# A change to a kernel

A Trainium2 kernel in raw Bass. Each change is traced through the code before it is run; then its result is given, and at the end why.

## The kernel

This version passes the check below. Parts that the changes do not touch are left out, as marked.

~~~python
import numpy as np
import concourse.bass as bass
from concourse import mybir
FP32 = mybir.dt.float32
BF16 = mybir.dt.bfloat16
ALU = mybir.AluOpType
ACT = mybir.ActivationFunctionType
AX = mybir.AxisListType
ENG = mybir.EngineType
P = 128
B, S, D = 2, 1024, 128
T = B * S
NT = T // P
TPB = S // P
BANK = 512
NC = T // BANK
# ... lines 17 to 19 left out
H, HD = 16, 8
NEG = 10000.0
EPS = 1e-5
TOPK_EPS = 1e-9
SHARED = 0.1
# ... lines 25 to 30 stand in the diff
FIRST_HEAD = [(12, 0), (8, 4)]
LONG, SHORT = 0, 1
SHORT_REST = [64, 96]
STEPS = 4
NEAR_KEYS = 3 * P - min(SHORT_REST)
# ... lines 36 to 57 left out
def blocks_of(L):
    return (L + 1) * NT + E - 1
def groups_of(L):
    n = blocks_of(L)
    return [range(g, min(g + GROUP, n)) for g in range(0, n, GROUP)]
class Signal:
    def __init__(self, nc, name, step=1):
        self.sem = nc.alloc_semaphore(name)
        self.n = 0
        self.base = 0
        self.step = step
    def by(self, instruction):
        self.n += self.step
        instruction.then_inc(self.sem, self.step)
        return self.n
    def at(self, k):
        return self.base + k * self.step
# ... lines 75 to 95 left out
def build(nc, a, out):
# ... lines 97 to 104 left out
    ident = sb("ident", [P, P])
# ... lines 106 to 147 left out
    before = sb("before", [P, P], BF16)
# ... lines 149 to 160 left out
    routed_x = [nc.dram_tensor(f"routed_x{L}", [blocks_of(L) * P, D], FP32).ap() for L in range(2)]
    routed_y = [nc.dram_tensor(f"routed_y{L}", [blocks_of(L) * P, D], FP32).ap() for L in range(2)]
    rows = sb("rows", [P, 2, GROUP, D])
    rowsT = sb("rowsT", [P, 2, BANK])
    hidden = sb("hidden", [P, 3, FJ, P])
    y_rows = sb("y_rows", [P, 2, GROUP, D])
# ... lines 167 to 206 left out
    banks = [psum[:, n * BANK:(n + 1) * BANK] for n in range(8)]
    pairs = [psum[:, n * BANK:(n + 2) * BANK] for n in (2, 4, 0)]
    turned = psum[:, 6 * BANK:8 * BANK]
    def sig(name):
        return Signal(nc, name)
    def dma(name):
        return Signal(nc, name, 16)
    eps_made, ident_made, const_made, mask_made, zeros_made, counting_made, ones_made, pads_made = map(sig, (
        "eps_made", "ident_made", "const_made", "mask_made", "zeros_made", "counting_made", "ones_made", "pads_made"))
    x_in = [dma(f"x_in{c}") for c in range(NC)]
    ids_in, biases_in, guard_in, shared_in, stored_out = map(dma, ("ids_in", "biases_in", "guard_in", "shared_in", "stored_out"))
    qk_in, v_in, v_biases_in = dma("qk_in"), dma("v_in"), dma("v_biases_in")
    weights_in = [dma(f"weights_in{L}") for L in range(2)]
# ... lines 220 to 226 stand in the diff
    dve_step, act_step, pool_step = sig("dve_step"), sig("act_step"), sig("pool_step")
    moments, std_made, normed, flipped, xnT_made = map(sig, ("moments", "std_made", "normed", "flipped", "xnT_made"))
    shifted, normed_act = sig("shifted"), sig("normed_act")
    bq0_ready, bq1_ready = sig("bq0_ready"), sig("bq1_ready")
    qk_multiplied, qk_made, v_multiplied, v_added, v_made = map(sig, (
        "qk_multiplied", "qk_made", "v_multiplied", "v_added", "v_made"))
    scored, max_made, exped, probs_flipped, probsT_made, valued, y_made, attn_multiplied, attn_read, attn_made = map(sig, (
        "scored", "max_made", "exped", "probs_flipped", "probsT_made", "valued", "y_made", "attn_multiplied",
# ... lines 235 to 242 stand in the diff
        "squared", "summed", "norms_read", "norms_flipped", "flag_made"))
    tops_made = sig("tops_made")
    v1_multiplied, v1_made, keys_made = sig("v1_multiplied"), sig("v1_made"), sig("keys_made")
    searched, found_read, rows_placed = map(sig, ("searched", "found_read", "rows_placed"))
    shared_up, shared_hidden, shared_down, shared_read = map(sig, ("shared_up", "shared_hidden", "shared_down", "shared_read"))
    s_done, p_made, pv_done, heads_read, merged_made, projected = map(sig, (
        "s_done", "p_made", "pv_done", "heads_read", "merged_made", "projected"))
    every = [tops_made, eps_made, ident_made, const_made, mask_made, zeros_made, counting_made, ones_made, pads_made, ids_in, biases_in,
# ... lines 251 to 262 stand in the diff
        return slice(4 * c, 4 * c + 4)
    def cols(c):
        return slice(c * BANK, (c + 1) * BANK)
    def over_experts(col):
        return col[:, :].unsqueeze(2).to_broadcast([P, NT, E])
    def bias_of(L, i):
        return bvo[:, L, i, :].unsqueeze(1).to_broadcast([P, 4, D])
# ... lines 270 to 275 stand in the diff
    def projections_general():
        return [("q", c, half) for c in range(NC) for half in range(2)]
    def keys_of_step(A, b, half, j):
        if A.general:
            return kp_general[:, half, j // TPB, j % TPB * P:(j % TPB + 1) * P]
# ... lines 281 to 287 left out
    def in_values(values, parity, lo, hi):
        return values.rearrange("p (r q i) -> p r q i", q=2, i=SLOT)[:, :, parity, lo:hi]
# ... lines 290 to 309 left out
    BEHIND_AT = [{sum(tiles[0:i]): i for i in range(1, TPB) if tiles[i] > 0} for tiles in BEHIND_TILES]
# ... lines 311 to 317 left out
    def pool_scatter(L, parts, pace):
        for k in parts:
            gpsimd.wait_ge(placed.sem, placed.at(L + k + 1))
            for t in range(NT):
                pace(k * NT + t)
                scattered[L].by(gpsimd.indirect_dma_start(
                    out=routed_x[L][:, :], out_offset=bass.IndirectOffsetOnAxis(ap=slots_u[k][:, t:t + 1], axis=0),
                    in_=xn[:, t, :], in_offset=None))
    def pool_gather(L, k, tiles, n0, target, signal, pace):
        for i, t in enumerate(tiles):
# ... lines 328 to 331 left out
    def pool_keys(b):
        gpsimd.wait_ge(weights_in[1].sem, weights_in[1].at(N_WEIGHTS[1]))
# ... lines 334 to 336 left out
    def pool(A):
        eps_made.by(gpsimd.memset(eps[:, :], EPS))
        t = pool_step.by(gpsimd.memset(ident[:, :], 0.0))
        gpsimd.wait_ge(pool_step.sem, t)
        ident_made.by(gpsimd.affine_select(
            out=ident[:, :], in_=ident[:, :], compare_op=ALU.not_equal, fill=1.0, base=0,
# ... lines 343 to 375 left out
        gpsimd.wait_ge(normed.sem, normed.at(NC - 1))
        gpsimd.wait_ge(normed_act.sem, normed_act.at(1))
        gpsimd.wait_ge(zeroed[0].sem, zeroed[0].at(len(groups_of(0))))
        pool_scatter(0, [0], lambda n: pool_after_rows(0, n))
        gpsimd.wait_ge(xnT_made.sem, xnT_made.at(NC))
        gpsimd.wait_ge(scattered[0].sem, scattered[0].at(NT))
        for i in range(2):
            gpsimd.wait_ge(y_stored[i].sem, y_stored[i].at(loads_before[1][i]))
        for c in range(NC):
            pool_gather(0, 0, range(4 * c, 4 * c + 4), 4 * c, xn, picked[c], lambda n: pool_after_rows(1, n))
        gpsimd.wait_ge(normed.sem, normed.at(2 * NC - 1))
        gpsimd.wait_ge(zeroed[1].sem, zeroed[1].at(len(groups_of(1))))
        if not A.general:
            pool_keys(0)
            pool_keys(1)
# ... lines 391 to 394 left out
        if A.general:
# ... lines 396 to 398 left out
            for half in range(2):
                for parity in range(2):
                    t = pads_made.by(gpsimd.memset(
                        sums_at[:, half, parity * TPB:(parity + 1) * TPB, :, parity * SLOT + HD], 1.0))
            gpsimd.wait_ge(pads_made.sem, t)
        gpsimd.wait_ge(scattered[1].sem, scattered[1].at(2 * NT))
        for i in range(2):
            gpsimd.wait_ge(y_stored[i].sem, y_stored[i].at(loads_before[1][i] + len(groups_of(1)[i::2])))
        for c in range(NC):
            for k in range(2):
                pool_gather(1, k, range(4 * c, 4 * c + 4), 8 * c + 4 * k, (picked1, xn)[k], picked_of[c][k],
                            no_pace if A.general else pool_after_step)
        if A.general:
            yield
            for _ in range(2 * B - 1):
                yield
    def sp_weights0():
        ld = weights_in[0]
# ... lines 417 to 420 left out
    def sp_layer1():
        ld = weights_in[1]
# ... lines 423 to 435 left out
        for i, name in enumerate(("bv", "bo")):
# ... lines 437 to 444 left out
        yield from sp_zero(1)
    def sp_experts(L):
        experts_in[L].by(sync.dma_start(w1_all[:, :, :], a[f"L{L}_W1"].rearrange("e d f -> d e f")))
        experts_in[L].by(sync.dma_start(w2_all[:, :, :, :].rearrange("p e j d -> p (e j) d"),
                                        a[f"L{L}_W2"].rearrange("e (j p) d -> p (e j) d", p=P)))
    def sp_zero(L):
        for group in groups_of(L):
            m = len(group)
            zeroed[L].by(sync.dma_start(
                routed_x[L][group[0] * P:(group[0] + m) * P, :].rearrange("(k p) d -> p k d", p=P),
                zeros[:, :].unsqueeze(1).to_broadcast([P, m, D])))
            yield
    def sp_routed(L, beside):
        groups = groups_of(L)
# ... lines 459 to 468 stand in the diff
        for g in range(len(groups)):
            if g + 2 < len(groups):
                load_rows(g + 2)
            for _ in range(3):
                next(beside, None)
            b0, m = groups[g][0], len(groups[g])
            sync.wait_ge(y_read.sem, y_read.at(blocks_before[L] + groups[g][-1] + 1))
            y_stored[g % 2].by(sync.dma_start(
                routed_y[L][b0 * P:(b0 + m) * P, :].rearrange("(k p) d -> p k d", p=P), y_rows[:, g % 2, 0:m, :]))
    def sp(A):
        x_dram = a["L0_attn_x"].rearrange("b (t p) d -> p (b t) d", p=P)
        for c in range(NC):
            x_in[c].by(sync.dma_start(x[:, part(c), :], x_dram[:, part(c), :]))
        ids_in.by(sync.dma_start(ids[:, :, :], a["ids"]))
        sync.wait_ge(zeros_made.sem, zeros_made.at(1))
        for _ in sp_zero(0):
# ... lines 485 to 489 left out
        for _ in later:
# ... lines 491 to 495 left out
        sync.wait_ge(down_done.sem, down_done.at(blocks_of(0)))
# ... lines 497 to 501 left out
        if A.general:
            for _ in range(2 * B + 1):
# ... lines 504 to 506 left out
        if in_parts(A, NC - 1):
            pieces[-1:] = [slice(NT - 4, NT - 2), slice(NT - 2, NT)]
        for n, tiles in enumerate(pieces):
# ... lines 510 to 512 left out
    def keep_busy(n):
        for _ in range(n):
            tensor.transpose(banks[7][:, 0:P], ident[:, :], ident[:, :])
    def pe_flip_xn(c, bank):
        for k in range(4):
            last = tensor.transpose(bank[:, k * P:(k + 1) * P], xn[:, 4 * c + k, :], ident[:, :])
# ... lines 519 to 524 left out
    def pe_counts(L, bank):
        n = E * NT
        flat = chosen[:, :, :].rearrange("p e t -> p (e t)")
        tensor.wait_ge(counting_made.sem, counting_made.at(2))
        tensor.wait_ge(ones_made.sem, ones_made.at(2))
        tensor.wait_ge(centred.sem, centred.at(L + 1))
# ... lines 531 to 555 stand in the diff
            for j in range(FJ):
                last = tensor.matmul(banks[2 + b % 2][:, j * P:(j + 1) * P], w1_block[:, b % 2, j * P:(j + 1) * P],
                                     rowsT[:, g % 2, k * P:(k + 1) * P], start=True, stop=True)
            up_done.by(last)
        def down(b):
            if b >= 4:
                tensor.wait_ge(y_read.sem, y_read.at(b0 + b - 3))
            tensor.wait_ge(hidden_made.sem, hidden_made.at(b0 + b + 1))
            for j in range(FJ):
                last = tensor.matmul(banks[4 + b % 4][:, 0:D], hidden[:, b % 3, j, :],
# ... lines 566 to 581 stand in the diff
            if b == n_blocks - 1:
                yield
            down(b)
    def halves(A, t):
        return [0, GROUP] if t % TPB >= TPB - 2 else [0]
    def halves_before(A, t):
        return sum(len(halves(A, i)) for i in range(t))
    def pe_l0_attention(A, b, beside):
# ... lines 590 to 599 left out
        def flip_probs(t):
# ... lines 601 to 603 left out
            for j in range(A.key_tiles(t - first)):
                if j in halves(A, t)[1:]:
                    probs_flipped.by(last)
                last = tensor.transpose(turned[:, j * P:(j + 1) * P], probs[:, t % 2, j * P:(j + 1) * P], ident[:, :])
            probs_flipped.by(last)
        def value(t):
# ... lines 610 to 612 left out
            for j in range(n):
                if j in halves(A, t):
                    tensor.wait_ge(probsT_made.sem, probsT_made.at(halves_before(A, t) + halves(A, t).index(j) + 1))
# ... lines 616 to 640 left out
    def pe_projections(A, jobs, n0, b):
        sums = [0 if b == 0 else 4]
        def sum_squares(behind):
            while sums[0] < behind:
# ... lines 645 to 647 left out
                if at < 4:
                    c, half = of * CPB + at // 2, at % 2
                    tensor.wait_ge(squared.sem, squared.at(4 * of + at + 1))
                    kind, window = 1 + half, slice(48, 80)
                else:
                    c = of * CPB + 5 - at
                    tensor.wait_ge(proj_read.sem, proj_read.at(8 * of + at + 3))
                    kind, window = 0, slice(32, 64)
                summed.by(tensor.matmul(banks[7][32 * c:32 * c + 32, :], sum_heads[:, kind, window], squares[:, i % N_SQUARES, :],
                                        start=(at == 0 or at == 2), stop=(at >= 4), tile_position=(0, 32 * c)))
        for k, (kind, c, half) in enumerate(jobs):
# ... lines 659 to 667 left out
            else:
                k0, w = piece_of(A, c, 0)
                pe_near(A, bank, c, half, k0, w)
# ... lines 671 to 685 left out
    def pe_near(A, bank, b, half, k0, w):
        if not A.general:
            proj_done.by(tensor.matmul(bank[:, 0:w], wk1[:, half, :], xnT[:, b * S + k0:b * S + k0 + w], start=True, stop=True))
            return
        tensor.matmul(bank[:, 0:w], wk1[:, half, :], xnT[:, b * S + k0:b * S + k0 + w], start=True, stop=False)
        proj_done.by(tensor.matmul(bank[:, 0:w], key_lhs[:, half, :], key_rhs[:, k0:k0 + w], start=False, stop=True))
# ... lines 692 to 709 left out
    def pe_search(A, step, taken):
        kind, at, piece = step
        b = at // TPB
        k = taken[0]
        if kind == "place":
# ... lines 715 to 718 left out
            for half in range(2):
                for m in range(4):
                    last = tensor.transpose(pairs[k % 3][:, half * BANK + m * P:half * BANK + (m + 1) * P],
                                            max_rows[:, m, half, :], ident[:, :])
# ... lines 723 to 729 left out
        for half in range(2):
            keys = keys_searched(A, b, half, piece)
            for r in range(QUADS):
                pair = pairs[(k + r // 2) % 3]
                lo = r % 2 * BANK + half * 2 * P
                rows_ = slice(32 * r, 32 * r + 32)
                last = tensor.matmul(pair[:, lo:lo + 2 * P].rearrange("p (q k) -> p q k", q=2),
# ... lines 737 to 753 left out
        if k == 3:
            shared_down.by(last)
    def search_of_tile(A, n):
        if A.general:
            return []
# ... lines 759 to 765 stand in the diff
            tensor.wait_ge(pads_made.sem, pads_made.at(N_PADS))
            tensor.wait_ge(proj_read.sem, proj_read.at(8 * B))
            tensor.wait_ge(v1_made.sem, v1_made.at(1))
        for n in range(NT):
            pe_shared_up(n)
            if n == 1 and not A.general:
                tensor.wait_ge(norms_read.sem, norms_read.at(1))
                tensor.transpose(banks[7][0:1, 0:P], norms[:, :], ident[:, :])
                tensor.wait_ge(tops_made.sem, tops_made.at(1))
                norms_flipped.by(tensor.matmul(banks[7][0:1, P:P + 1], tops0[:, 0:1], tops0[:, 1:2], start=True, stop=True))
                tensor.wait_ge(v1_made.sem, v1_made.at(B))
            if n == NT - 1:
                pe_shared_down(n - 4)
            for step in search_of_tile(A, n):
                pe_search(A, step, taken)
            if n == 4 and not A.general:
                tensor.wait_ge(flag_made.sem, flag_made.at(1))
                yield
            if 4 <= n < NT - 1:
                pe_shared_down(n - 4)
# ... lines 786 to 792 stand in the diff
        c_first = batches[0] * CPB
        c_last = (batches[-1] + 1) * CPB - 1
        def scores(s, step):
            c, half, j = step
# ... lines 797 to 799 left out
            for r in range(QUADS):
                rows_ = slice(32 * r, 32 * r + 32)
# ... lines 802 to 832 left out
        for s, step in enumerate(steps):
# ... lines 834 to 843 left out
        for _ in range(KEEPING):
            tensor.transpose(banks[4][:, 0:P], ident[:, :], ident[:, :])
# ... lines 846 to 850 left out
    def taken_by_tile(A, n):
        steps = A.search_steps(range(B))
        return sum(2 if step[0] == "tile" else 1 for step in steps[:steps.index(("tile", n, 0)) + 1])
    def search_taken(A, rounds):
        return sum(2 if step[0] == "tile" else 1 for batches in A.rounds()[0:rounds] for step in A.search_steps(batches))
    def pe(A):
# ... lines 857 to 872 left out
        def flip0(c):
            if c == ACT_CHUNK:
                tensor.wait_ge(normed_act.sem, normed_act.at(1))
# ... lines 876 to 880 left out
        tensor.wait_ge(qk_in.sem, qk_in.at(2))
        project_qk0(0)
        flip0(1)
        tensor.wait_ge(v_in.sem, v_in.at(2))
# ... lines 885 to 896 left out
        def free_of_counts():
            tensor.wait_ge(counts_read.sem, counts_read.at(1))
            tensor.wait_ge(v_made.sem, v_made.at(NC))
            tensor.wait_ge(weights_in[0].sem, weights_in[0].at(N_WEIGHTS[0]))
        def free_of_attention():
# ... lines 902 to 911 stand in the diff
        def flips(*chunks):
            for c in chunks:
                tensor.wait_ge(normed.sem, normed.at(NC + c))
                pe_flip_xn(c, banks[(2, 4, 5, 1)[c]])
        pe_l0_attention(A, 1, {})
        tensor.wait_ge(weights_in[1].sem, weights_in[1].at(N_WEIGHTS[1]))
# ... lines 918 to 928 left out
        next(jobs)
        next(jobs)
        pe_logits(0, banks[0])
        next(jobs)
        pe_logits(1, banks[0])
        next(jobs)
        if not A.general:
            next(jobs)
            next(jobs)
        flips(2)
        if not A.general:
            next(jobs)
            next(jobs)
# ... lines 942 to 948 left out
        next(jobs)
        tensor.wait_ge(attn_read.sem, attn_read.at(NT))
        flips(3)
        next(jobs)
        tensor.wait_ge(xnT_made.sem, xnT_made.at(NC + 4))
        pe_logits(3, banks[0])
        for _ in range(2):
            next(jobs)
        pe_counts(1, banks[1])
        for _ in jobs:
# ... lines 959 to 962 left out
        tensor.wait_ge(counts_read.sem, counts_read.at(2))
        def free_of_search():
            if not A.general:
                tensor.wait_ge(found_read.sem, found_read.at(search_taken(A, 1)))
            tensor.wait_ge(shared_read.sem, shared_read.at(NC))
# ... lines 968 to 980 stand in the diff
            return
        end_of_routed()
        yield
        taken = [0]
# ... lines 985 to 1011 left out
    def act_routed(L, func):
        b0 = blocks_before[L]
        scalar.wait_ge(weights_in[L].sem, weights_in[L].at(N_WEIGHTS[L]))
        scalar.wait_ge(named.sem, named.at(L + 1))
        for b in range(blocks_of(L)):
            e = nc.values_load(block_expert[L][0:1, b:b + 1], engines=[ENG.Activation], min_val=0, max_val=E - 1)
            if b >= 3:
                scalar.wait_ge(down_done.sem, down_done.at(b0 + b - 2))
            scalar.wait_ge(up_done.sem, up_done.at(b0 + b + 1))
# ... lines 1021 to 1023 left out
            hidden_made.by(last)
    def act_l0_attention(A, b, beside):
# ... lines 1026 to 1034 left out
        for t in range(first, first + TPB):
# ... lines 1036 to 1039 left out
            for i in range(len(starts) - 1):
                piece = slice(starts[i], starts[i + 1])
# ... lines 1042 to 1051 left out
    def act_tanh0(c):
        scalar.wait_ge(picked[c].sem, picked[c].at(4))
        tanh_made.by(scalar.activation(ffn[:, part(c), :], xn[:, part(c), :], ACT.Tanh, scale=0.5))
    def act_projections(A, jobs, n0, i0):
        i = i0
        for k, (kind, c, half) in enumerate(jobs):
# ... lines 1058 to 1067 left out
            elif kind == "q":
# ... lines 1069 to 1073 left out
                if i >= N_SQUARES:
                    scalar.wait_ge(summed.sem, summed.at(SUMS.index(i - N_SQUARES) + 1))
# ... lines 1076 to 1078 left out
            else:
# ... lines 1080 to 1083 left out
                if i >= N_SQUARES:
                    scalar.wait_ge(summed.sem, summed.at(SUMS.index(i - N_SQUARES) + 1))
# ... lines 1086 to 1088 left out
    def act_keys_general(half, piece, bank):
        part_ = slice(piece * BANK, (piece + 1) * BANK)
# ... lines 1091 to 1101 left out
    def act_heads(A, batches, beside):
        s0 = steps_before(A, batches[0])
        for s in range(sum(len(A.steps(b)) for b in batches)):
# ... lines 1105 to 1113 left out
    def act(A):
# ... lines 1115 to 1117 left out
        for i, name in enumerate(("Wq", "Wk")):
            qk_in.by(scalar.dma_start(wqko0[:, i, :], a[f"L0_attn_{name}"]))
        for i, name in enumerate(("bq", "bk")):
            biases_in.by(scalar.dma_start(bqk0[:, i:i + 1], a[f"L0_attn_{name}"].rearrange("(p o) -> p o", o=1)))
        v_in.by(scalar.dma_start(wvr0[:, 0:D], a["L0_attn_Wv"]))
# ... lines 1123 to 1135 left out
        def normalise0(c):
            scalar.wait_ge(shifted.sem, shifted.at(1))
            for t in range(4 * c, 4 * c + 4):
                last = scalar.activation(xn[:, t, :], x[:, t, :], ACT.Identity, bias=shift[:, t % 4:t % 4 + 1], scale=rstd[:, t:t + 1])
            normed_act.by(last)
        act_root(0, 0)
        v_in.by(scalar.dma_start(wvr0[:, D:D + E], a["L0_router"]))
        v_biases_in.by(scalar.dma_start(bvr0[:, D:D + E], a["L0_ffn_br"].partition_broadcast(P)))
        v_biases_in.by(scalar.dma_start(bvr0[:, 0:D], a["L0_attn_bv"].partition_broadcast(P)))
# ... lines 1145 to 1172 left out
        scalar.wait_ge(weights_in[1].sem, weights_in[1].at(N_WEIGHTS[1]))
# ... lines 1174 to 1179 left out
        for _ in range(3):
            next(jobs)
        act_root(NC + 2, 2)
        next(jobs)
        act_tanh0(3)
        if not A.general:
            next(jobs)
            next(jobs)
        copies(2)
        for _ in jobs:
# ... lines 1190 to 1195 left out
        next(jobs)
        copies(3)
        for _ in jobs:
# ... lines 1199 to 1209 left out
        def exp_logits():
            scalar.wait_ge(centred.sem, centred.at(3))
            exped_logits.by(scalar.activation(logits[:, :, :], logits[:, :, :], ACT.Exp))
            exped_logits.by(scalar.activation(top2[:, :], top2[:, :], ACT.Exp))
# ... lines 1214 to 1244 left out
        last = dve_step.by(vector.reciprocal(rstd[:, part(c)], std[:, part(c)]))
# ... lines 1246 to 1250 left out
        last = dve_step.by(vector.tensor_reduce(top[:, :], values[:, :, :], AX.X, ALU.max))
        yield
        vector.wait_ge(dve_step.sem, last)
        last = dve_step.by(vector.tensor_tensor(work[:, :, :], values[:, :, :], over_experts(top), ALU.is_equal))
        vector.wait_ge(dve_step.sem, last)
        last = dve_step.by(vector.tensor_tensor(
            work[:, :, :], work[:, :, :], first_rank[:, :].unsqueeze(1).to_broadcast([P, NT, E]), ALU.mult))
        vector.wait_ge(dve_step.sem, last)
        yield
        last = dve_step.by(vector.tensor_reduce(top_rank[:, :], work[:, :, :], AX.X, ALU.max))
        vector.wait_ge(dve_step.sem, last)
        last = dve_step.by(vector.tensor_tensor(onehot[:, :, :], work[:, :, :], over_experts(top_rank), ALU.is_equal))
        vector.wait_ge(dve_step.sem, last)
    def dve_dispatch(L, bank):
        n_blocks = blocks_of(L)
        as_et = [hot[k][:, :, :].rearrange("p t e -> p e t") for k in range(L + 1)]
        if L == 0:
            vector.wait_ge(ids_in.sem, ids_in.at(1))
            centred.by(vector.tensor_copy(chosen[:, :, :], as_et[0]))
        else:
            centred.by(vector.tensor_tensor(chosen[:, :, :], as_et[0], as_et[1], ALU.add))
# ... lines 1272 to 1275 left out
        vector.wait_ge(counted.sem, counted.at(L + 1))
        last = dve_step.by(vector.tensor_tensor_scan(
            upto[:, :, :].rearrange("p e t -> p (e t)"), ones_f[:, :], in_tile, 0.0, ALU.mult, ALU.add))
        vector.wait_ge(dve_step.sem, last)
        vector.tensor_copy(cum[:, 1:E + 1], upto[:, :, NT - 1])
        last = counts_read.by(vector.tensor_tensor(
            place[:, :, :], bank[:, 0:n].rearrange("p (e t) -> p e t", t=NT), upto[:, :, :], ALU.add))
        yield
        vector.wait_ge(counts_read.sem, last)
        last = dve_step.by(vector.tensor_tensor(count[:, 1:E + 1], cum[:, 1:E + 1], cum[:, 0:E], ALU.subtract))
        vector.wait_ge(dve_step.sem, last)
        last = dve_step.by(vector.tensor_tensor(
            over[:, :, :], count[:, 1:E + 1].unsqueeze(2).to_broadcast([P, E, NT]),
            ids[:, 1, 0:NT].unsqueeze(1).to_broadcast([P, E, NT]), ALU.is_gt))
        yield
        vector.wait_ge(dve_step.sem, last)
        last = dve_step.by(vector.tensor_reduce(n_blk[:, 1:E + 1], over[:, :, :], AX.X, ALU.add))
        vector.wait_ge(dve_step.sem, last)
        last = dve_step.by(vector.tensor_tensor_scan(end[:, 1:E + 1], ones_f[:, 0:E], n_blk[:, 1:E + 1], 0.0, ALU.mult, ALU.add))
        vector.wait_ge(dve_step.sem, last)
        last = dve_step.by(vector.scalar_tensor_tensor(out=base[:, 0:E], in0=end[:, 0:E], scalar=float(P), in1=cum[:, 0:E],
                                                       op0=ALU.mult, op1=ALU.subtract))
        yield
        vector.wait_ge(dve_step.sem, last)
        last = dve_step.by(vector.tensor_tensor(
            place[:, :, :], place[:, :, :], base[:, 0:E].unsqueeze(2).to_broadcast([P, E, NT]), ALU.add))
        for k, o in enumerate(as_et):
# ... lines 1303 to 1306 left out
            with nc.allow_low_precision(reason="whole numbers of one row each"):
                last = placed.by(vector.tensor_reduce(slots_u[k][:, :], product[:, :, :].rearrange("p e t -> p t e"), AX.X, ALU.add))
            vector.wait_ge(placed.sem, last)
            last = dve_step.n
        yield
        last = dve_step.by(vector.tensor_tensor(
            past[:, 0:n_blocks, :], end[0:1, 1:E + 1].unsqueeze(1).to_broadcast([1, n_blocks, E]),
            ids[0:1, 0, 0:n_blocks].unsqueeze(2).to_broadcast([1, n_blocks, E]), ALU.is_le))
        vector.wait_ge(dve_step.sem, last)
        last = dve_step.by(vector.tensor_reduce(block_f[:, 0:n_blocks], past[:, 0:n_blocks, :], AX.X, ALU.add))
        vector.wait_ge(dve_step.sem, last)
        named.by(vector.tensor_scalar(block_expert[L][:, 0:n_blocks], block_f[:, 0:n_blocks], float(E - 1), None, ALU.min))
    def dve_route_top_one():
# ... lines 1320 to 1323 left out
        yield from dve_one_hot(v_logits[:, :, D:D + E], hot[0], top1)
        yield from dve_dispatch(0, banks[1])
    def dve_route_top_two():
# ... lines 1327 to 1330 left out
        yield from dve_one_hot(logits, hot[0], top1)
        last = dve_step.by(vector.scalar_tensor_tensor(out=rest[:, :, :], in0=hot[0][:, :, :], scalar=-3.0e38,
                                                       in1=logits[:, :, :], op0=ALU.mult, op1=ALU.add))
        vector.wait_ge(dve_step.sem, last)
        yield from dve_one_hot(rest, hot[1], top2)
        yield from dve_dispatch(1, banks[1])
        yield
        vector.tensor_tensor(logits[:, :, :], logits[:, :, :], over_experts(top1), ALU.subtract)
        centred.by(vector.tensor_tensor(top2[:, :], top2[:, :], top1[:, :], ALU.subtract))
    def dve_weights():
        vector.wait_ge(exped_logits.sem, exped_logits.at(2))
        last = dve_step.by(vector.tensor_reduce(top1[:, :], logits[:, :, :], AX.X, ALU.add))
        vector.wait_ge(dve_step.sem, last)
        last = dve_step.by(vector.scalar_tensor_tensor(out=top_rank[:, :], in0=top1[:, :], scalar=TOPK_EPS, in1=top2[:, :],
                                                       op0=ALU.mult, op1=ALU.add))
        vector.wait_ge(dve_step.sem, last)
        last = dve_step.by(vector.tensor_scalar(top_rank[:, :], top_rank[:, :], 1.0, None, ALU.add))
        vector.wait_ge(dve_step.sem, last)
        last = dve_step.by(vector.reciprocal(weight1[:, :], top_rank[:, :]))
        vector.wait_ge(dve_step.sem, last)
        last = dve_step.by(vector.tensor_tensor(weight2[:, :], top2[:, :], weight1[:, :], ALU.mult))
        vector.wait_ge(dve_step.sem, last)
    def dve_tops(n):
        if n < 2 * NC:
            i, c = divmod(n, NC)
            dve_step.by(vector.tensor_reduce(tops_of[:, i, c:c + 1], (qT, kT)[i][:, cols(c)], AX.X, ALU.max))
            return
        vector.wait_ge(dve_step.sem, dve_step.n)
# ... lines 1359 to 1372 stand in the diff
                vector.wait_ge(up_done.sem, up_done.at(b0 + b - 1))
            w1_made.by(vector.tensor_copy(
                w1_block[:, b % 2, :], w1_all[:, bass.ds(value[b], 1), :].rearrange("p o f -> p (o f)")))
        vector.wait_ge(experts_in[L].sem, experts_in[L].at(2))
        if L == 1:
            vector.wait_ge(shared_in.sem, shared_in.at(3))
        vector.wait_ge(named.sem, named.at(L + 1))
# ... lines 1380 to 1391 stand in the diff
                vector.wait_ge(y_stored[g % 2].sem, y_stored[g % 2].at(loads_before[L][g % 2] + g // 2))
            vector.wait_ge(down_done.sem, down_done.at(b0 + b + 1))
            y_read.by(vector.tensor_tensor(
                y_rows[:, g % 2, k, :], banks[4 + b % 4][:, 0:D],
                b2_rows[L][:, bass.ds(value[b], 1), :].rearrange("p o d -> p (o d)"), ALU.add))
            if b in beside:
                beside[b]()
    def dve_gate0(c):
        vector.wait_ge(attn_made.sem, attn_made.at(4 * c + 4))
        vector.wait_ge(tanh_made.sem, tanh_made.at(c + 1))
        last = dve_step.by(vector.scalar_tensor_tensor(
            out=ffn[:, part(c), :], in0=ffn[:, part(c), :], scalar=1.0, in1=xn[:, part(c), :], op0=ALU.add, op1=ALU.mult))
        vector.wait_ge(dve_step.sem, last)
        last = dve_step.by(vector.scalar_tensor_tensor(
            out=ffn[:, part(c), :], in0=ffn[:, part(c), :], scalar=0.5, in1=attn[:, part(c), :], op0=ALU.mult, op1=ALU.mult))
# ... lines 1407 to 1411 left out
        last = dve_step.by(vector.tensor_scalar(picked1[:, part(c), :], picked1[:, part(c), :], 0.5, 0.5, ALU.mult, ALU.add))
        vector.wait_ge(dve_step.sem, last)
        last = dve_step.by(vector.tensor_tensor(picked1[:, part(c), :], picked1[:, part(c), :], ffn[:, part(c), :], ALU.mult))
        vector.wait_ge(dve_step.sem, last)
        last = dve_step.by(vector.tensor_tensor(ffn[:, part(c), :], picked1[:, part(c), :], bias_of(1, 1), ALU.mult))
        vector.wait_ge(dve_step.sem, last)
        last = gated.by(vector.tensor_tensor(x[:, part(c), :], x[:, part(c), :], ffn[:, part(c), :], ALU.add))
        vector.wait_ge(gated.sem, last)
    def dve_l0_attention(A, b, beside, ahead_of_last=None):
        first = b * TPB
        def scale(t):
            i = t - first
            w = A.key_tiles(i) * P
            pair = pairs[t % 2]
            vector.wait_ge(scored.sem, scored.at(t + 1))
            if (i + 1) * P < w:
                vector.tensor_scalar(pair[:, (i + 1) * P:w], pair[:, (i + 1) * P:w], -NEG, None, ALU.add)
            last = dve_step.by(vector.tensor_tensor(pair[:, i * P:(i + 1) * P], pair[:, i * P:(i + 1) * P], mask[:, :], ALU.add))
            vector.wait_ge(dve_step.sem, last)
            max_made.by(vector.tensor_reduce(neg_max[:, t:t + 1], pair[:, 0:w], AX.X, ALU.max, negate=True))
        def output(t):
            vector.wait_ge(exped.sem, exped.at(t + 1))
            last = dve_step.by(vector.reciprocal(inv_sum[:, t:t + 1], row_sum[:, t:t + 1]))
            vector.wait_ge(attn_multiplied.sem, attn_multiplied.at(t + 1))
            vector.wait_ge(dve_step.sem, last)
            last = attn_read.by(vector.scalar_tensor_tensor(
                out=attn[:, t, :], in0=banks[1][:, 0:D], scalar=inv_sum[:, t:t + 1], in1=bvo[:, 0, 1, :],
                op0=ALU.mult, op1=ALU.add))
            vector.wait_ge(attn_read.sem, last)
            attn_made.by(vector.tensor_relu(attn[:, t, :], attn[:, t, :]))
        scale(first)
        scale(first + 1)
        for t in range(first, first + TPB):
            if t + 2 < first + TPB:
                scale(t + 2)
            for step in beside.get(t - first, ()):
                step()
            if t > first:
                output(t - 1)
        if ahead_of_last:
            ahead_of_last()
        output(first + TPB - 1)
    def dve_put_values(values, bank, parity, half, psum_at, rows_=slice(0, P)):
# ... lines 1455 to 1458 left out
    def dve_values_near(A, b):
        vector.wait_ge(v1_multiplied.sem, v1_multiplied.at(b + 1))
        for half in range(2):
# ... lines 1462 to 1464 left out
            dve_put_values(values[0], NEAR_VALUES[b], SHORT, half, 2 * D + QUADS * HD * half, slice(0, m))
            dve_put_values(values[0], NEAR_VALUES[b], LONG, half, 2 * D + QUADS * HD * half, slice(m, P))
# ... lines 1467 to 1479 left out
        kind, at, piece = step
# ... lines 1481 to 1509 left out
    def search_count(A, k):
        n = 0
        for i, step in enumerate(step for batches in A.rounds() for step in A.search_steps(batches)):
# ... lines 1513 to 1517 left out
        last = dve_step.by(vector.tensor_reduce(
            norm_row[:, :, :, :], banks[7][0:1, 0:P].rearrange("o (b c w h) -> o w b h c", w=2, b=B, c=CPB), AX.X, ALU.max))
        vector.wait_ge(dve_step.sem, last)
        last = dve_step.by(vector.tensor_tensor(norm_row[:, 0, :, :], norm_row[:, 0, :, :], norm_row[:, 1, :, :], ALU.mult))
        vector.wait_ge(dve_step.sem, last)
        last = dve_step.by(vector.tensor_tensor(
            norm_row[:, 0, :, :], norm_row[:, 0, :, :], limits[:, :].unsqueeze(1).to_broadcast([1, B, H]), ALU.subtract))
        vector.wait_ge(dve_step.sem, last)
        last = dve_step.by(vector.tensor_reduce(
            worst[:, :], norm_row[:, 0, :, :].rearrange("o b h -> o (b h)"), AX.X, ALU.max))
        vector.wait_ge(dve_step.sem, last)
        last = dve_step.by(vector.scalar_tensor_tensor(
            out=worst[:, :], in0=banks[7][0:1, P:P + 1], scalar=SCORE_LIMIT, in1=worst[:, :], op0=ALU.subtract, op1=ALU.max))
        vector.wait_ge(dve_step.sem, last)
        flag_made.by(vector.tensor_scalar(flag[:, :], worst[:, :], 0.0, None, ALU.is_lt))
    def dve_combine(c):
        last = dve_step.by(vector.tensor_tensor(
            ffn[:, part(c), :], ffn[:, part(c), :], shared_b2[:, :].unsqueeze(1).to_broadcast([P, 4, D]), ALU.add))
        for k, (source, weight) in enumerate(((picked1, weight1), (xn, weight2))):
            vector.wait_ge(picked_of[c][k].sem, picked_of[c][k].at(4))
# ... lines 1538 to 1543 left out
    def dve_heads(A, batches, beside):
        c_first = batches[0] * CPB
        c_last = (batches[-1] + 1) * CPB - 1
        def project(c):
            vector.wait_ge(projected.sem, projected.at(c + 1))
            if in_parts(A, c):
                dve_finish(slice(4 * c, 4 * c + 2), in_rows(LAST_OUT[0])[:, 0:2, :], dve_step)
                vector.wait_ge(projected.sem, projected.at(c + 2))
                dve_finish(slice(4 * c + 2, 4 * c + 4), in_rows(LAST_OUT[1])[:, 2:4, :], heads_read)
            else:
                dve_output(A, c, SUM_BANK if c < c_last else LAST_OUT[0])
        def merge(u, q, all_read):
            c, half = divmod(u, 2)
            k = slice(q.start // 32, q.stop // 32)
# ... lines 1558 to 1572 left out
        for u in range(2 * c_first, 2 * (c_first + CPB * len(batches))):
# ... lines 1574 to 1576 left out
            for i in range(parts):
                merge(u, slice(i * BANK // parts, (i + 1) * BANK // parts), i == parts - 1)
# ... lines 1579 to 1589 left out
        last = signal.by(vector.tensor_tensor(picked1[:, tiles, :], heads, picked1[:, tiles, :], ALU.mult))
# ... lines 1591 to 1595 left out
    def dve(A):
# ... lines 1597 to 1601 left out
        def moments0(c):
            vector.wait_ge(x_in[c].sem, x_in[c].at(1))
# ... lines 1604 to 1612 left out
        last = dve_step.by(vector.reciprocal(rstd[:, part(ACT_CHUNK)], std[:, part(ACT_CHUNK)]))
        vector.wait_ge(dve_step.sem, last)
        shifted.by(vector.scalar_tensor_tensor(out=shift[:, :], in0=mv[:, part(ACT_CHUNK), 0], scalar=-1.0,
# ... lines 1616 to 1618 left out
        vector.wait_ge(v_biases_in.sem, v_biases_in.at(2))
        for c in range(NC):
            values0(c)
        routing = dve_route_top_one()
        for _ in range(ROUTED_AHEAD0):
            next(routing)
# ... lines 1625 to 1631 stand in the diff
        bq1_ready.by(vector.scalar_tensor_tensor(out=bq1_made[:, :], in0=bq1[:, :], scalar=HD ** -0.5,
                                                 in1=slot_cols[:, 2:4], op0=ALU.mult, op1=ALU.add))
        last = dve_step.by(vector.tensor_scalar(shared_b2[:, :], shared_b2[:, :], SHARED, None, ALU.mult))
        vector.wait_ge(dve_step.sem, last)
        dve_l0_attention(A, 1, {
# ... lines 1637 to 1644 left out
        routing = dve_route_top_two()
        for _ in range(ROUTED_AHEAD + 1):
            next(routing)
        if not A.general:
            dve_values_near(A, 0)
        for _ in range(PLACED_AT - ROUTED_AHEAD - 1):
            next(routing)
# ... lines 1652 to 1659 left out
        for _ in routing:
# ... lines 1661 to 1665 left out
        routed1 = dve_routed(1, {})
        for n in range(NT):
# ... lines 1668 to 1670 left out
            if n == NT - 3:
                next(routed1)
        next(routed1)
        if not A.general:
            dve_search(A, A.search_steps(range(B))[-1], taken)
        for _ in routed1:
# ... lines 1677 to 1705 left out
    for program in quick:
        next(program)
    held = nc.values_load(flag[0:1, 0:1], min_val=0, max_val=1)
    for program in quick:
        for _ in program:
            pass
    for s in every:
        s.base = s.n
    with nc.If(held < 1):
        nc.all_engine_barrier()
        meeting = [engine_program(Arm(True)) for engine_program in (pool, sp, pe, act, dve)]
        while meeting:
            ended = [next(program, "end") for program in meeting]
# ... lines 1719 to 1731 left out
def kernel(**inputs):
    import concourse.bacc as bacc
    from concourse.bass_utils import run_bass_kernel_spmd
# ... lines 1735 to 1744 left out
    for L in range(2):
# ... lines 1746 to 1771 left out
    for half in range(2):
        m = SHORT_REST[half]
        pieces = [(SHORT, 0, m, S - P - m), (LONG, m, 3 * P, S - 3 * P + m), (SHORT, 3 * P, 4 * P, S - P)]
        for parity, lo, hi, k0 in pieces:
            for quad in range(QUADS):
                at, h = 32 * quad + SLOT * parity, head_at(half, quad, parity)
                key_adds[at:at + HD, half, lo:hi] = g["L1_attn_bk"][h * HD:(h + 1) * HD, None]
                key_adds[at + MAX_AT, half, lo:hi] = 1.0
                key_adds[at + BIAS_AT, half, lo:hi] = np.float32(slope(h)) * position[k0:k0 + hi - lo]
# ... lines 1781 to 1801 left out
~~~

## The check

Each version is built for the chip and then run in the instruction-level simulator with its race detector on. The run must end, and the outputs must be finite and agree with the reference within bounds. A version can fail by a data race, a semaphore race, a deadlock, NaN or inf, wrong values, a read of memory that it has not written, or a refusal by the build. The simulator fills memory that was never written with NaN and refuses most reads of bytes that still belong to an earlier tile.

## Change 1, to the kernel above

~~~diff
--- before.py
+++ after.py
@@ -25,6 +25,8 @@
 UNDERFLOW = 105.0
 MAX_BLOCKS = 48
 GROUP = BANK // P
+SQUARE = 32
+SQUARES_ACROSS = P // SQUARE
 SLOT = 16
 QUADS = 4
 MAX_AT, BIAS_AT = HD, HD + 1
@@ -220,7 +222,7 @@
     experts_in = [dma(f"experts_in{L}") for L in range(2)]
     zeroed = [dma(f"zeroed{L}") for L in range(2)]
     scattered = [dma(f"scattered{L}") for L in range(2)]
-    rows_in = [dma(f"rows_in{i}") for i in range(2)]
+    rows_in, first_rows_in = [dma(f"rows_in{i}") for i in range(2)], dma("first_rows_in")
     y_stored = [dma(f"y_stored{i}") for i in range(2)]
     picked = [dma(f"picked{c}") for c in range(NC)]
     picked_of = [[dma(f"picked_of{c}_{k}") for k in range(2)] for c in range(NC)]
@@ -235,8 +237,8 @@
         "attn_read", "attn_made"))
     routed, logits_made, centred, exped_logits, counted, counts_read, placed, named = map(sig, (
         "routed", "logits_made", "centred", "exped_logits", "counted", "counts_read", "placed", "named"))
-    rows_flipped, rowsT_made, w1_made, up_done, hidden_made, down_done, y_read = map(sig, (
-        "rows_flipped", "rowsT_made", "w1_made", "up_done", "hidden_made", "down_done", "y_read"))
+    rowsT_made, w1_made, up_done, hidden_made, down_done, y_read = map(sig, (
+        "rowsT_made", "w1_made", "up_done", "hidden_made", "down_done", "y_read"))
     tanh_made, combined, gated, x_made = map(sig, ("tanh_made", "combined", "gated", "x_made"))
     proj_done, proj_read = sig("proj_done"), sig("proj_read")
     squared, summed, norms_read, norms_flipped, flag_made = map(sig, (
@@ -251,12 +253,12 @@
              guard_in, shared_in, stored_out, dve_step, act_step, pool_step, moments, std_made, normed, flipped,
              xnT_made, bq0_ready, bq1_ready, qk_multiplied, qk_made, v_multiplied, v_added, v_made, scored, max_made, exped,
              probs_flipped, probsT_made, valued, y_made, attn_multiplied, attn_read, attn_made, routed, logits_made,
-             centred, exped_logits, counted, counts_read, placed, named, rows_flipped, rowsT_made, w1_made, up_done,
+             centred, exped_logits, counted, counts_read, placed, named, rowsT_made, w1_made, up_done,
              hidden_made, down_done, y_read, tanh_made, gated, x_made, proj_done, proj_read, squared, summed,
              norms_read, norms_flipped, flag_made, v1_multiplied, v1_made, keys_made, searched, found_read, rows_placed, combined,
              shared_up, shared_hidden, shared_down, shared_read, s_done, p_made, pv_done, heads_read, merged_made,
              projected]
-    every += x_in + [qk_in, v_in, v_biases_in, shifted, normed_act] + weights_in + experts_in + zeroed + scattered + rows_in + y_stored + picked + sum(picked_of, [])
+    every += x_in + [qk_in, v_in, v_biases_in, shifted, normed_act, first_rows_in] + weights_in + experts_in + zeroed + scattered + rows_in + y_stored + picked + sum(picked_of, [])
     N_WEIGHTS = [4, 16]
     N_PADS = 1 + 2 * (3 + B)
     def part(c):
@@ -270,6 +272,15 @@
     blocks_before = [0, blocks_of(0)]
     groups_before = [0, len(groups_of(0))]
     loads_before = [[0, 0], [len(groups_of(0)[i::2]) for i in range(2)]]
+    def pieces_of(L, g):
+        m = len(groups_of(L)[g])
+        return [(0, 1), (1, m)] if g == 0 else [(0, m)]
+    def pieces_before(L, g):
+        return sum(len(pieces_of(l, i)) for l in range(L + 1) for i in range(len(groups_of(l))) if l < L or i < g)
+    def signal_of_rows(L, g, lo):
+        if (lo, len(pieces_of(L, g))) == (0, 2):
+            return first_rows_in, L + 1
+        return rows_in[g % 2], loads_before[L][g % 2] + g // 2 + 1
     def projections(b):
         c0, c1 = b * CPB, b * CPB + 1
         return [("q", c0, 0), ("q", c0, 1), ("q", c1, 0), ("q", c1, 1), ("near", b, 0), ("near", b, 1), ("all", c1, 0), ("all", c0, 0)]
@@ -459,10 +470,15 @@
         g0 = groups_before[L]
         def load_rows(g):
             if g0 + g >= 2:
-                sync.wait_ge(rows_flipped.sem, rows_flipped.at(g0 + g - 1 if g >= 2 else g0))
-            b0, m = groups[g][0], len(groups[g])
-            rows_in[g % 2].by(sync.dma_start(
-                rows[:, g % 2, 0:m, :], routed_x[L][b0 * P:(b0 + m) * P, :].rearrange("(k p) d -> p k d", p=P)))
+                sync.wait_ge(rowsT_made.sem, rowsT_made.at(pieces_before(L, max(g - 1, 0))))
+            for lo, hi in pieces_of(L, g):
+                k0 = groups[g][0] + lo
+                from_rows = routed_x[L][k0 * P:(k0 + hi - lo) * P, :].rearrange("(k r) d -> r k d", r=SQUARE)
+                landed, _ = signal_of_rows(L, g, lo)
+                for j in range(SQUARES_ACROSS):
+                    dims = slice(j * SQUARE, (j + 1) * SQUARE)
+                    landed.by(sync.dma_start(
+                        rows[dims, g % 2, lo:hi, :].rearrange("r k (i c) -> r (k i) c", c=SQUARE), from_rows[:, :, dims]))
         sync.wait_ge(scattered[L].sem, scattered[L].at(NT * (L + 1)))
         load_rows(0)
         load_rows(1)
@@ -531,25 +547,15 @@
         tensor.matmul(bank[:, 0:n], before[:, :], flat, start=True, stop=True)
         counted.by(tensor.matmul(bank[:, n:2 * n], ones_b[:, :], flat, start=True, stop=True))
     NEAR_VALUES = [banks[6], banks[0]]
-    FIRST_ROWS = [banks[2], banks[6]]
-    def bank_of_rows(L, g):
-        return FIRST_ROWS[L] if g == 0 else banks[g % 2]
     def pe_routed(L, free):
-        n_blocks, groups = blocks_of(L), groups_of(L)
-        g0, b0 = groups_before[L], blocks_before[L]
+        n_blocks, b0 = blocks_of(L), blocks_before[L]
         value = {}
-        def flip_rows(g):
-            tensor.wait_ge(rows_in[g % 2].sem, rows_in[g % 2].at(loads_before[L][g % 2] + g // 2 + 1))
-            if g >= 2:
-                tensor.wait_ge(rowsT_made.sem, rowsT_made.at(g0 + g - 1))
-            for k in range(len(groups[g])):
-                last = tensor.transpose(bank_of_rows(L, g)[:, k * P:(k + 1) * P], rows[:, g % 2, k, :], ident[:, :])
-            rows_flipped.by(last)
         def up(b):
             g, k = divmod(b, GROUP)
             value[b] = nc.values_load(block_expert[L][0:1, b:b + 1], engines=[ENG.PE], min_val=0, max_val=E - 1)
-            if k == 0:
-                tensor.wait_ge(rowsT_made.sem, rowsT_made.at(g0 + g + 1))
+            starts = [lo for lo, hi in pieces_of(L, g)]
+            if k in starts:
+                tensor.wait_ge(rowsT_made.sem, rowsT_made.at(pieces_before(L, g) + starts.index(k) + 1))
             if b >= 2:
                 tensor.wait_ge(hidden_made.sem, hidden_made.at(b0 + b - 1))
             tensor.wait_ge(w1_made.sem, w1_made.at(b0 + b + 1))
@@ -566,16 +572,11 @@
                                      w2_all[:, bass.ds(value[b], 1), j, :].rearrange("p o d -> p (o d)"),
                                      start=(j == 0), stop=(j == FJ - 1))
             down_done.by(last)
-        flip_rows(0)
-        yield
         tensor.wait_ge(named.sem, named.at(L + 1))
         tensor.wait_ge(experts_in[L].sem, experts_in[L].at(2))
         up(0)
         for b in range(n_blocks):
-            g = b // GROUP
             if b + 1 < n_blocks:
-                if (b + 1) % GROUP == GROUP // 2 and g + 1 < len(groups):
-                    flip_rows(g + 1)
                 up(b + 1)
             if b == 0:
                 free()
@@ -759,7 +760,7 @@
         steps = A.search_steps(range(B))
         starts = [i for i, step in enumerate(steps) if step[0] == "tile"] + [len(steps) - 1]
         return steps[starts[n]:starts[n + 1]]
-    def pe_search_and_shared(A, routed1):
+    def pe_search_and_shared(A):
         taken = [0]
         tensor.wait_ge(shared_in.sem, shared_in.at(3))
         if not A.general:
@@ -786,7 +787,6 @@
         for n in range(NT - 4, NT):
             pe_shared_down(n)
         tensor.wait_ge(shared_hidden.sem, shared_hidden.at(4 * FJ))
-        next(routed1)
         if not A.general:
             pe_search(A, A.search_steps(range(B))[-1], taken)
     def pe_heads(A, batches, ahead_of_second):
@@ -902,10 +902,8 @@
             tensor.wait_ge(attn_read.sem, attn_read.at(TPB))
             tensor.wait_ge(probsT_made.sem, probsT_made.at(halves_before(A, TPB)))
         pe_l0_attention(A, 0, {0: [free_of_counts]})
-        routed0 = pe_routed(0, free_of_attention)
-        next(routed0)
         pe_l0_last(0)
-        for _ in routed0:
+        for _ in pe_routed(0, free_of_attention):
             pass
         tensor.wait_ge(hidden_made.sem, hidden_made.at(blocks_of(0)))
         tensor.wait_ge(y_read.sem, y_read.at(blocks_of(0)))
@@ -968,13 +966,12 @@
         if A.general:
             tensor.wait_ge(proj_read.sem, proj_read.at(2 * NC))
         routed1 = pe_routed(1, free_of_search)
-        yield from pe_search_and_shared(A, routed1)
+        yield from pe_search_and_shared(A)
         next(routed1)
         def end_of_routed():
             for _ in routed1:
                 pass
             tensor.wait_ge(y_read.sem, y_read.at(blocks_of(0) + blocks_of(1)))
-        tensor.wait_ge(rowsT_made.sem, rowsT_made.at(groups_before[1] + len(groups_of(1))))
         tensor.wait_ge(hidden_made.sem, hidden_made.at(blocks_of(0) + blocks_of(1)))
         if not A.general:
             pe_heads(A, range(B), end_of_routed)
@@ -1359,14 +1356,16 @@
         tops_made.by(vector.tensor_reduce(tops0[:, :], tops_of[:, :, :], AX.X, ALU.max))
     def dve_routed(L, beside):
         n_blocks, groups = blocks_of(L), groups_of(L)
-        g0, b0 = groups_before[L], blocks_before[L]
+        b0 = blocks_before[L]
         value = {}
-        def copy_rowsT(g):
-            m = len(groups[g]) * P
+        def turn_rows(g):
             if g >= 2:
                 vector.wait_ge(up_done.sem, up_done.at(b0 + groups[g - 2][-1] + 1))
-            vector.wait_ge(rows_flipped.sem, rows_flipped.at(g0 + g + 1))
-            rowsT_made.by(vector.tensor_copy(rowsT[:, g % 2, 0:m], bank_of_rows(L, g)[:, 0:m]))
+            for lo, hi in pieces_of(L, g):
+                landed, k = signal_of_rows(L, g, lo)
+                vector.wait_ge(landed.sem, landed.at(SQUARES_ACROSS * k))
+                rowsT_made.by(vector.transpose(rowsT[:, g % 2, lo * P:hi * P],
+                                               rows[:, g % 2, lo:hi, :].rearrange("p k d -> p (k d)")))
         def fetch_w1(b):
             value[b] = nc.values_load(block_expert[L][0:1, b:b + 1], engines=[ENG.DVE], min_val=0, max_val=E - 1)
             if b >= 2:
@@ -1380,12 +1379,12 @@
         fetch_w1(0)
         fetch_w1(1)
         yield
-        copy_rowsT(0)
+        turn_rows(0)
         yield
         for b in range(n_blocks):
             g, k = divmod(b, GROUP)
             if b + 1 < n_blocks and (b + 1) % GROUP == GROUP // 2 and g + 1 < len(groups):
-                copy_rowsT(g + 1)
+                turn_rows(g + 1)
             if b + 2 < n_blocks:
                 fetch_w1(b + 2)
             if k == 0 and g >= 2:
@@ -1625,7 +1624,8 @@
         vector.wait_ge(mask_made.sem, mask_made.at(1))
         vector.wait_ge(weights_in[0].sem, weights_in[0].at(N_WEIGHTS[0]))
         routed0 = dve_routed(0, {} if A.general else {4 + n: lambda n=n: dve_tops(n) for n in range(2 * NC + 1)})
-        dve_l0_attention(A, 0, {0: [lambda: next(routing, None)], 4: [lambda: next(routed0)]}, lambda: next(routed0))
+        dve_l0_attention(A, 0, {0: [lambda: next(routing, None)], 4: [lambda: next(routed0)]})
+        next(routed0)
         for _ in routed0:
             pass
         vector.wait_ge(weights_in[1].sem, weights_in[1].at(N_WEIGHTS[1]))
~~~

### Trace

1. Hunks, in order.
   - Constants: `SQUARE = 32`, `SQUARES_ACROSS = 4`.
   - Signals: adds DMA signal `first_rows_in`, drops `rows_flipped`; `every` follows.
   - Helpers: `pieces_of`, `pieces_before`, `signal_of_rows`.
   - `sp_routed.load_rows`: four DMAs per piece into `rows`, with a wait on `rowsT_made`.
   - `pe_routed`: loses `flip_rows`, its first `yield` and `FIRST_ROWS`; `up` waits on `rowsT_made` per piece.
   - `pe_search_and_shared`: loses `routed1` and one `next`.
   - `pe`: loses one `next(routed0)` and a `rowsT_made` wait before the heads.
   - `dve_routed`: `copy_rowsT` becomes `turn_rows`, from SBUF `rows` to SBUF `rowsT`.
   - `dve`: the second `next(routed0)` moves after `dve_l0_attention(A, 0, ...)`.

2. Load shapes. GROUP = 512 // 128 = 4. A whole group has lo=0, hi=4. The source `"(k r) d -> r k d"` with r=32 over 512 rows is [32, 16, 128], and `[:, :, dims]` makes it [32, 16, 32]. The destination `rows[dims, g % 2, 0:4, :]` is [32, 4, 128]; `"r k (i c) -> r (k i) c"` merges k (step 128, count 4) with i (step 32, count 4) to step 32, count 16, giving [32, 16, 32]. Piece (0,1) gives [32, 4, 32] on both sides, and piece (1,4) gives [32, 12, 32]. Partitions come from dim 0 alone, later dims stay in the row, and the last dim is contiguous on both sides. Each DMA has about 512 runs of 128 bytes, far below 65,535 per engine. Shapes and DMA form close.

3. Does the value come out transposed? For square j, the DMA puts x[128k + 32i + r, 32j + c] at partition 32j + r, column 128k + 32i + c. `vector.transpose` works on 32×32 blocks: the Trainium skill's VectorE page says a 128×128 input becomes a 4×4 grid of independently transposed blocks. After it, partition 32j + c, column 128k + 32i + r holds x[128k + 32i + r, 32j + c]. That is feature d = 32j + c on the partition and row number on the column, which is what `rowsT[:, g % 2, k * P:(k + 1) * P]` needs as the moving operand. With j=3, k=2, i=1, r=5, c=7, row 293 and feature 103 land at partition 103, column 293. The block transpose alone would be wrong; the DMA block placement supplies the other half.

4. Operand legality. Both operands are FP32 in SBUF, both start at partition 0, and both have 128·(hi−lo) columns, a multiple of 32. There is one tensor input, so the two-quadrant hang does not apply. The skill lists the DVE transpose as SBUF to SBUF with both dims divisible by 32; it names no dtype limit for that path (the 2-byte limit is on the DMA crossbar). The fp32 form is the one thing about the instruction that the Trainium skill does not say outright.

5. Load counts. Do four DMAs on one semaphore let a wait pass early? Group 0, piece (0,1): four increments of 16 on `first_rows_in`, with wait `landed.at(4 * 1)` = 64 in layer 0 and 128 in layer 1. Piece (1,4): `signal_of_rows` sees (1, 2), so it uses `rows_in[0]`, k = loads_before + 1, wait 64. Group 1: `rows_in[1]`, wait 64. Group 2: `rows_in[0]`, k=2, wait 128. Each group thus puts exactly four DMAs on its `rows_in`, so `loads_before` still counts rightly. With 16+E−1 blocks in layer 0, E=8 as a trial gives 6 groups, 3 per parity; layer 1 starts `rows_in[0]` at k=4, wait 256. The sum is met only when all four have completed.

6. Could a later load fill that count? `load_rows(2)` waits `rowsT_made.at(pieces_before(0, 1))` = 2, both pieces of group 0, and DVE increments those only after its waits of 64 have passed. `load_rows(3)` waits pieces_before(0, 2) = 3, after group 1. Layer 1, g=0 and g=1: `max(g - 1, 0)` = 0, so the wait is pieces_before(1, 0), every piece of layer 0 (7 with six groups). Layer 1, g=2: 9. So no two loads of one semaphore are in flight unless one wait covers both. The same waits close write-after-read on `rows` slot g % 2, since the increments come from the completed transposes that read it.

7. `rowsT` reads and writes. PE `up(0)`: starts [0, 1], k=0, waits pieces_before + 1 = 1. `up(1)`: k=1, waits 2. `up(2)` and `up(3)` have no new wait, and piece two covered their columns. `up(4)`: g=1, wait 2+1 = 3. In the last group with m blocks, starts is [0], and its piece writes 0 to m·128. The reverse: `turn_rows(g)` for g ≥ 2 waits `up_done.at(b0 + groups[g - 2][-1] + 1)`. For layer 1, g=0 and 1, DVE has already waited `down_done` for each layer 0 block, issued on PE after the matching `up`; the skill states that matmuls complete in program order. Closed.

8. Does the moved `next(routed0)` deadlock? DVE runs `output(first + TPB - 1)`, then `turn_rows(0)`. PE runs `pe_l0_last(0)` and then `up(0)`, whose wait needs `turn_rows(0)`. DVE's last output needs `attn_multiplied`, whose eighth increment must come from PE work before `up(0)`; the body of `pe_l0_last` is left out, but its call stands ahead of `pe_routed`. PE no longer needs SP or DVE between attention and that call. SP's `load_rows(0)` and `(1)` wait only on `scattered[0]` in layer 0. No cycle.

9. Steady state: DVE calls `turn_rows(g + 1)` at b = 4g + 1, before reading `down` of that block. PE needs it for `up(4g + 4)` at b = 4g + 3, after `down(4g + 2)`. For g=1, DVE at b=5 needs `up_done` 4 and load 2, which SP issues before its first `y_read` wait. Load 3 follows y of block 3 and is needed at DVE b=9. The chain always moves.

10. Generator positions. `pe_routed` now yields once, at b == n_blocks − 1. Layer 0 drains it with a `for`. In layer 1, the single `next(routed1)` after `pe_search_and_shared` goes to that last yield, and `end_of_routed` runs the last `down`. DVE still takes three steps: `fetch_w1` at NT − 3, `turn_rows(0)`, then the loop. In layer 1 `turn_rows(0)` precedes the final `dve_search`, and it needs only SP loads now, where PE's flip was needed before. PE's last `pe_search` awaits nothing from `turn_rows`.

11. PSUM. Does `up(0)` into `banks[2]` meet an unfinished reader of `pairs[0]`? The old flip wrote that same bank in layer 0 at an earlier point in the same PE stream with only a `rows_in` wait between. That alone is not proof: `flip_probs` lines are left out. But `up(0)` now waits `rowsT_made`, which DVE raises after `output(7)`, and each `output(t)` waits `exped.at(t + 1)`; so the exp reads and DVE's own score work of that batch are complete. `up(1)` on `banks[3]` follows. `down` on banks 4 to 7 is still behind `free()`. Closed by the new order itself.

12. Removed waits. The `rowsT_made` wait before `pe_heads` guarded PSUM banks that DVE copied from; `turn_rows` reads no PSUM, and `up` of the last group waits the last piece anyway. PE's lost `rows_in` wait reaches it through DVE and `rowsT_made`. `g0` remains defined in `sp_routed`; `dve_routed` and `pe_routed` no longer use it in the printed lines. One semaphore is added and one dropped.

13. Left-out lines such as `pool_after_rows` could name `rowsT_made`, whose count now grows by pieces; nothing printed shows such a use.

14. Weighing: no fault follows from the printed lines. The riskiest new access is DVE's read of `rows` filled by four DMAs per piece, closed by `vector.wait_ge(landed.sem, landed.at(SQUARES_ACROSS * k))` and, for reuse, by SP's wait on `pieces_before`. Residual doubt is the fp32 block transpose and the unseen lines. The forecast is a pass.

Verdict before the run: it passes the check (chance of passing: 88 in 100).

### Result

The version passed the check. It also gave the right result on a Trainium2 chip.

## Why change 1 passed

A near version failed with a semaphore race:

~~~text
SemaphoreRace: DVE (I-3560) waits for semaphore $128 rows_in0 >= 64, which can be met by SP (I-355) (incremented it to 16), SP (I-356) (incremented it to 32), SP (I-357) (incremented it to 48), SP (I-358) (incremented it to 64) and also by SP (I-359) (incremented it to 80), SP (I-360) (incremented it to 96), SP (I-361) (incremented it to 112), SP (I-362) (incremented it to 128): on hardware the wait may pass after either.
~~~

From that version to this one (the hunks that bear on the fault; 4 others are left out):

~~~diff
--- before.py
+++ after.py
@@ -223,5 +223,5 @@
     zeroed = [dma(f"zeroed{L}") for L in range(2)]
     scattered = [dma(f"scattered{L}") for L in range(2)]
-    rows_in = [dma(f"rows_in{i}") for i in range(2)]
+    rows_in, first_rows_in = [dma(f"rows_in{i}") for i in range(2)], dma("first_rows_in")
     y_stored = [dma(f"y_stored{i}") for i in range(2)]
     picked = [dma(f"picked{c}") for c in range(NC)]
@@ -272,11 +272,14 @@
     blocks_before = [0, blocks_of(0)]
     groups_before = [0, len(groups_of(0))]
-    stores_before = [[0, 0], [len(groups_of(0)[i::2]) for i in range(2)]]
+    loads_before = [[0, 0], [len(groups_of(0)[i::2]) for i in range(2)]]
     def pieces_of(L, g):
         m = len(groups_of(L)[g])
         return [(0, 1), (1, m)] if g == 0 else [(0, m)]
-    def pieces_before(L, g, step=1):
-        ahead = [(l, i) for l in range(L + 1) for i in range(len(groups_of(l))) if l < L or i < g]
-        return sum(len(pieces_of(l, i)) for l, i in ahead if (i - g) % step == 0)
+    def pieces_before(L, g):
+        return sum(len(pieces_of(l, i)) for l in range(L + 1) for i in range(len(groups_of(l))) if l < L or i < g)
+    def signal_of_rows(L, g, lo):
+        if (lo, len(pieces_of(L, g))) == (0, 2):
+            return first_rows_in, L + 1
+        return rows_in[g % 2], loads_before[L][g % 2] + g // 2 + 1
     def projections(b):
         c0, c1 = b * CPB, b * CPB + 1
@@ -472,7 +475,8 @@
                 k0 = groups[g][0] + lo
                 from_rows = routed_x[L][k0 * P:(k0 + hi - lo) * P, :].rearrange("(k r) d -> r k d", r=SQUARE)
+                landed, _ = signal_of_rows(L, g, lo)
                 for j in range(SQUARES_ACROSS):
                     dims = slice(j * SQUARE, (j + 1) * SQUARE)
-                    rows_in[g % 2].by(sync.dma_start(
+                    landed.by(sync.dma_start(
                         rows[dims, g % 2, lo:hi, :].rearrange("r k (i c) -> r (k i) c", c=SQUARE), from_rows[:, :, dims]))
         sync.wait_ge(scattered[L].sem, scattered[L].at(NT * (L + 1)))
@@ -1358,6 +1362,7 @@
             if g >= 2:
                 vector.wait_ge(up_done.sem, up_done.at(b0 + groups[g - 2][-1] + 1))
-            for i, (lo, hi) in enumerate(pieces_of(L, g)):
-                vector.wait_ge(rows_in[g % 2].sem, rows_in[g % 2].at(SQUARES_ACROSS * (pieces_before(L, g, 2) + i + 1)))
+            for lo, hi in pieces_of(L, g):
+                landed, k = signal_of_rows(L, g, lo)
+                vector.wait_ge(landed.sem, landed.at(SQUARES_ACROSS * k))
                 rowsT_made.by(vector.transpose(rowsT[:, g % 2, lo * P:hi * P],
                                                rows[:, g % 2, lo:hi, :].rearrange("p k d -> p (k d)")))
~~~

The likeliest place to break is the split first group: `pieces_of` gives `[(0, 1), (1, m)]`, and SP issues all eight DMAs of both pieces with no wait between. DVE wants to start on the first piece alone. `signal_of_rows` sends the first piece to `first_rows_in` and the second to `rows_in[0]`, so in layer 0 each wait is for 64 on a semaphore that only its own four DMAs can have raised. Later loads on `rows_in[0]` stand behind SP's `rowsT_made` wait, which DVE meets only after its load waits have passed.

The near version put both pieces on `rows_in[g % 2]`. Its message names this: the wait `rows_in0 >= 64` can be met by I-355 to I-358 (16 to 64) and also by I-359 to I-362 (80 to 128). The deciding rule is in the message and in the Trainium skill's DMA page: DMAs complete independently, and increments from a later DMA in flight can fill the count, so a partial sum does not say which bytes landed. Four DMAs sharing a semaphore are sound here because the wait asks for their full sum.

The values are right because the DMAs place 32×32 squares transposed as blocks and `vector.transpose` turns each one.

The trace in hindsight. The forecast was right. Steps 5 and 6 decided it: 64 per piece on separate signals, and SP's waits at 2, 3, 7 and 9 pieces (7 and 9 under step 5's trial of E=8, since E is not printed) keep a later load from filling a count; the recount agrees. Step 8 rested partly on the left-out body of `pe_l0_last`, step 10 on left-out parts of `pe_search`, and step 13 on `pool_after_rows`. Step 11 closed only layer 0; in layer 1 `up(0)` and `up(1)` write banks 2 and 3 before `free()`, and the lines that clear the search from them are left out. The passing run and the right result on a chip settle the fp32 block transpose doubt of step 4; the run found no deadlock from the moved `next(routed0)`.

To carry over. When one DMA load is split into pieces that are waited for one by one, check that no other piece increments the same semaphore unless its increments are ordered after the wait or after the increments the wait counts: without such an order a wait for part of the sum needs its own semaphore, while a wait for the full sum may share one.
